# A change to a kernel

A Trainium2 kernel in raw Bass. Each change is traced through the code before it is run; then its result is given, and at the end why.

## The inputs

From the reference program:

~~~python
kernel_name = 'mk_lm_tower_d1_tok_ids2048_r4_351864'
~~~

The reference program's inputs, by name, type and shape:

~~~text
x: int32 [1, 2048]
L0_tok_emb_table: float32 [128, 512]
L0_tok_norm_weight: float32 [512]
L0_tok_proj_weight: float32 [512, 512]
L0_attn_Wq: float32 [16, 512, 32]
L0_attn_bq: float32 [16, 32]
L0_attn_Wk: float32 [16, 512, 32]
L0_attn_bk: float32 [16, 32]
L0_attn_Wv: float32 [16, 512, 32]
L0_attn_bv: float32 [16, 32]
L0_attn_Wo: float32 [512, 512]
L0_attn_bo: float32 [512]
L0_ffn_gate_w: float32 [512, 8]
L0_ffn_up_w: float32 [512, 2048]
L0_ffn_down_w: float32 [2048, 512]
L0_ffn_expert_weight: float32 [512, 512]
L0_ffn_ln_gamma: float32 [512]
L0_ffn_ln_beta: float32 [512]
~~~

## The kernel

This version passes the check below. Parts that the changes do not touch are left out, as marked.

~~~python
import concourse.bass as bass
from concourse import mybir
from contextlib import ExitStack
F32 = mybir.dt.float32
F16 = mybir.dt.float16
I32 = mybir.dt.int32
ALU = mybir.AluOpType
ACT = mybir.ActivationFunctionType
AX = mybir.AxisListType
ABSMAX = bass.bass_isa.ReduceOp.absmax
P = 128
SEQ = 2048
DM = 512
KC = DM // P
HEADS = 16
HD = DM // HEADS
INTER = 2048
IC = INTER // P
NEXP = 8
GT = 512
GROUPS = SEQ // GT
TILES = GT // P
HQ = HEADS // 4
UNITS = HQ * TILES
UBUF = 4
RING = 3
EXPERT_BANK = (0, 1, 0, 0)
# ... lines 28 to 33 stand in the diff
EPS_LN = 1e-5
def tower(nc, ids_col, emb, norm_w, proj_t, wq, wk, wv, bq, bk, bv, wo, bo, up, down, expert, gate, gamma, beta, out):
    ctx = ExitStack()
    with ctx:
        def sb(name, shape, dt):
            return ctx.enter_context(nc.sbuf_tensor(name, shape, dt))
        def sem(name):
            return ctx.enter_context(nc.semaphore(name))
        wo_hl = sb("wo_hl", [P, 2, KC, DM], F16)
        up_hl = sb("up_hl", [P, 2, KC, INTER], F16)
        ex_hl = sb("ex_hl", [P, 2, KC, DM], F16)
        dn_hl = sb("dn_hl", [P, 2, IC, DM], F16)
# ... lines 46 to 49 left out
        lnc = sb("lnc", [P, SEQ // P, P], F32)
        val = sb("val", [P, DM], F32)
        prob = sb("prob", [P, UBUF, 4, P], F32)
        probT = sb("probT", [P, 2, 4, GT], F32)
        yt_hl = sb("yt_hl", [P, 2, HQ, GT], F16)
        rawu = sb("rawu", [P, KC * INTER], F32)
        tokr = rawu[:, 0:1024].rearrange("p (b n) -> p b n", b=2)
        xrow = rawu[:, 1024:2048].rearrange("p (b n) -> p b n", b=2)
        h1 = rawu[:, 2048:4096].rearrange("p (j n) -> p j n", j=TILES)
        h1b = rawu[:, 4096:6144].rearrange("p (j n) -> p j n", j=TILES)
        xt_hl = rawu[:, 6144:8192].bitcast(F16).rearrange("p (a k t) -> p a k t", a=2, k=KC)
        rawd = sb("rawd", [P, IC * DM], F32)
# ... lines 62 to 65 left out
        sq_hl = rawd[:, 5120:5120 + RING * DM].bitcast(F16).rearrange("p (b a n) -> p b a n", b=RING, a=2)
        gam = rawd[:, 5120 + RING * DM:5120 + RING * DM + DM]
# ... lines 68 to 78 stand in the diff
        colT = pflat[:, 2 * DM:3 * DM].rearrange("p (k v) -> p k v", k=KC)
        kT = pflat[:, 3 * DM:4 * DM].rearrange("p (k v) -> p k v", k=KC)
# ... lines 81 to 87 stand in the diff
        identh = sflat[:, 3 * DM + 2 * P:3 * DM + 2 * P + P // 2].bitcast(F16)
        ident = sb("ident", [P, P], F32)
        tri = sb("tri", [P, P], F16)
        ones = sb("ones", [P, P], F16)
        lnb = sb("lnb", [P, 2], F32)
# ... lines 93 to 97 left out
        mxs = sb("mxs", [P, 4], F32)
# ... lines 99 to 103 left out
        inv = sb("inv", [P, 8], F32)
        scl = sb("scl", [P, 8], F32)
        kap = sb("kap", [P, 4], F32)
# ... lines 107 to 119 left out
        vex = sb("vex", [P, TILES], F32)
        rsx = sb("rsx", [P, TILES], F32)
# ... lines 122 to 128 left out
        SC, TK, VL, WO, EX, GA, UP, DN = range(8)
        KO, KE, KY = range(3)
        bank = [ctx.enter_context(nc.psum_tensor(f"bank{i}", [P, 512], F32)) for i in range(8)]
        psY, psU, psS, psT = bank[0:4], bank[4:6], bank[6], bank[7]
        ld = {n: sem("ld_" + n) for n in ("idc", "emb", "nw", "proj", "wq", "wk", "wv", "bqk", "bv", "bo",
                                          "wo", "up0", "up1", "up2", "up3", "gate", "ex", "dn", "gam")}
        s_iota, s_pool0, s_dve, s_act = sem("s_iota"), sem("s_pool0"), sem("s_dve"), sem("s_act")
        s_ohr, s_cnt, s_lnraw, s_unseen, s_lnc = (sem(n) for n in ("s_ohr", "s_cnt", "s_lnraw", "s_unseen", "s_lnc"))
# ... lines 137 to 143 stand in the diff
            "s_whi", "s_wlo", "s_uphi", "s_uplo", "s_dnhi", "s_dnlo"))
        s_scored, s_added, s_max, s_exp, s_rec, s_norm, s_trn, s_pt = (sem(n) for n in (
            "s_scored", "s_added", "s_max", "s_exp", "s_rec", "s_norm", "s_trn", "s_pt"))
        s_pv, s_yh, s_yl = sem("s_pv"), sem("s_yh"), sem("s_yl")
        s_tg, s_wo, s_tokr, s_h1, s_bn, s_agg, s_ve, s_rs, s_x, s_xt, s_xh, s_xl, s_h1b = (sem(n) for n in (
            "s_tg", "s_wo", "s_tokr", "s_h1", "s_bn", "s_agg", "s_ve", "s_rs", "s_x", "s_xt", "s_xh", "s_xl", "s_h1b"))
        s_gate, s_top, s_rout, s_up, s_relu, s_sq, s_sh, s_sl, s_dn, s_ex, s_moe = (sem(n) for n in (
# ... lines 151 to 154 left out
        def need(eng, s, value):
            if isinstance(value, int) and value <= 0:
                return
            eng.wait_ge(s, value)
# ... lines 159 to 162 left out
        def _(sp):
            for b in range(2):
                sp.sem_inc(s_out[b], 16)
            def load(dst, src, name):
                sp.dma_start(dst, src).then_inc(ld[name], 16)
            load(row, emb, "emb")
# ... lines 169 to 174 stand in the diff
            load(wk_sb, wk.rearrange("(k p) n -> p k n", p=P), "wk")
# ... lines 176 to 182 stand in the diff
            load(rawg[:, :, :], gate.rearrange("(k p) n -> p k n", p=P), "gate")
            load(rawd[:, :].rearrange("p (k n) -> p k n", k=IC), down.rearrange("(k p) n -> p k n", p=P), "dn")
# ... lines 185 to 196 left out
        def _(pool):
# ... lines 198 to 211 left out
            def rsqrt(dst, src, n):
                return nc.gpsimd.tensor_tensor(dst, src, half[:, 0:n], ALU.pow)
# ... lines 214 to 228 stand in the diff
            pool.wait_ge(s_ssw, 2)
            nc.gpsimd.partition_all_reduce(amw[:, :], ssw[:, :], P, ABSMAX).then_inc(s_amw, 1)
            pool.wait_ge(s_amw, 2)
            nc.gpsimd.tensor_tensor(am[:, WO:EX + 1], amw[:, :], root[:, 0:2], ALU.pow).then_inc(s_am, 1)
            for k in range(1, KC):
                up_low(k)
            pool.wait_ge(s_ssq, 4)
            nc.gpsimd.partition_all_reduce(ams[:, :], ssq[:, :], P, ABSMAX).then_inc(s_ams, 1)
            pool.wait_ge(s_ams, 1)
            nc.gpsimd.tensor_tensor(ams[:, 0:2], ams[:, 0:2], ams[:, 2:4], ALU.add).then_inc(s_ams, 1)
            pool.wait_ge(s_ams, 2)
# ... lines 240 to 254 stand in the diff
                pool.wait_ge(s_zn, g * TILES + j + 1)
                nc.gpsimd.tensor_tensor(y[:, j], y[:, j], gam, ALU.mult).then_inc(s_zg, 1)
# ... lines 257 to 263 stand in the diff
                row_plus_beta(j, 0)
            with pool.Fori(0, GROUPS - 1) as g:
# ... lines 266 to 278 left out
        def _(act):
            def copy(dst, src, scale=None):
                if scale is None:
                    return nc.scalar.copy(dst, src)
                return nc.scalar.activation(dst, src, ACT.Copy, scale=scale)
            act.wait_ge(s_rowT, 1)
# ... lines 285 to 327 stand in the diff
                act.wait_ge(ld["dn"], 16)
                nc.scalar.activation(dn_hl[:, 1, 4 * k:4 * k + 4].rearrange("p k n -> p (k n)"),
                                     rawd[:, k * 2048:(k + 1) * 2048], ACT.Square,
                                     accum_out=ssq[:, k:k + 1]).then_inc(s_ssq, 1)
            def exps(u, g):
                act.wait_ge(s_max, g * UNITS + u + 1)
                for h in range(4):
# ... lines 335 to 343 stand in the diff
                copy(probT[:, q % 2, :, j * P:(j + 1) * P],
                     ps[:, :].rearrange("p (h t) -> p h t", h=4)).then_inc(s_pt, 1)
            def evac_y(q, g):
                act.wait_ge(s_pv, g * HQ + q + 1)
                copy(yt_hl[:, 0, q], psT[:, :]).then_inc(s_yh, 1)
            def token_rows(j, g, ps=psS):
                act.wait_ge(s_tg, g * TILES + j + 1)
# ... lines 351 to 360 stand in the diff
                                     scale=2.0 ** -(XSHIFT + RSHIFT)).then_inc(s_relu, 1)
                act.wait_ge(s_relu, g * IC + i + 1)
# ... lines 363 to 368 left out
                copy(sq_hl[:, i % RING, 0], sqr[:, i % 2]).then_inc(s_sh, 1)
            def shared_norm(j, g):
                act.wait_ge(s_nb, g + 1)
# ... lines 372 to 402 stand in the diff
                    square(i, g)
# ... lines 404 to 408 left out
                evac_probs(UNITS - 1, g + 1)
# ... lines 410 to 420 stand in the diff
                square(i, GROUPS - 1)
        @block.vector
        def _(dve):
            chain = [0]
            def link(ins):
                chain[0] += 1
                ins.then_inc(s_dve, 1)
                dve.wait_ge(s_dve, chain[0])
            def largest(col, src, ax):
                return nc.vector.tensor_reduce(mx[:, col:col + 1], src, ax, ALU.max, apply_absolute_value=True)
# ... lines 431 to 434 left out
            def scales(a, b, n):
                dve.wait_ge(s_am, n)
                link(nc.vector.tensor_scalar(p2[:, a:b], am[:, a:b], 2.0 ** -100, 2.0 ** 100, ALU.max, ALU.min))
                link(nc.vector.tensor_scalar(p2[:, a:b].bitcast(I32), p2[:, a:b].bitcast(I32), 0x7F800000, None,
                                             ALU.bitwise_and))
                link(nc.vector.tensor_scalar(inv[:, a:b], p2[:, a:b], 2.0 ** -TOP, None, ALU.mult))
                link(nc.vector.tensor_scalar(scl[:, a:b].bitcast(I32), p2[:, a:b].bitcast(I32), 0x7F800000, None,
                                             ALU.bitwise_xor))
                link(nc.vector.tensor_scalar(scl[:, a:b], scl[:, a:b], 2.0 ** (TOP - 1), None, ALU.mult))
                nc.vector.tensor_scalar(p2[:, a:b], scl[:, a:b], 1.0, None, ALU.mult).then_inc(s_scl, 1)
# ... lines 445 to 455 left out
            nc.vector.tensor_scalar(stat[:, 0, 0:1], stat[:, 0, 3:4], 1.0 / DM, EPS_RMS, ALU.mult,
                                    ALU.add).then_inc(s_var0, 1)
            dve.wait_ge(ld["nw"], 16)
            dve.wait_ge(s_rs0, 1)
# ... lines 460 to 465 stand in the diff
            nc.vector.tensor_scalar(stat[:, 0, 1:2], stat[:, 0, 3:4], 1.0 / DM, EPS_RMS, ALU.mult,
                                    ALU.add).then_inc(s_var0, 1)
# ... lines 468 to 478 left out
            link(largest(TK, tok[:, :], AX.X))
# ... lines 480 to 504 stand in the diff
            nc.vector.tensor_tensor(val[:, :], psT[:, :], bv_sb, ALU.add).then_inc(s_vsum, 1)
            dve.wait_ge(s_vsum, 1)
            link(largest(VL, val[:, :], AX.X))
            dve.wait_ge(s_tab, 1)
# ... lines 509 to 532 stand in the diff
                link(nc.vector.tensor_scalar(kap[:, KY:KY + 1], kap[:, KY:KY + 1], kap[:, KY:KY + 1], inv[:, DN:DN + 1],
# ... lines 534 to 545 stand in the diff
                    prob[:, u % UBUF], ps[:, :].rearrange("p (h v) -> p h v", h=4), inv[:, SC:SC + 1],
                    lnc[:, bass.ds(tile, 1), :].broadcast_to([P, 4, P]), ALU.mult, ALU.add).then_inc(s_added, 1)
                dve.wait_ge(s_added, g * UNITS + u + 1)
                nc.vector.tensor_reduce(nmax[:, u % UBUF], prob[:, u % UBUF], AX.X, ALU.max, negate=True).then_inc(s_max, 1)
            def normalise(u, g):
                dve.wait_ge(s_exp, g * UNITS + u + 1)
                nc.vector.reciprocal(rinv[:, u % UBUF], rsum[:, u % UBUF]).then_inc(s_rec, 1)
                dve.wait_ge(s_rec, g * UNITS + u + 1)
                nc.vector.tensor_tensor(prob[:, u % UBUF], prob[:, u % UBUF],
                                        rinv[:, u % UBUF].unsqueeze(2).broadcast_to([P, 4, P]), ALU.mult).then_inc(s_norm, 1)
# ... lines 556 to 561 stand in the diff
                need(dve, s_h1b, g * TILES)
                nc.vector.scalar_tensor_tensor(h1[:, j], ps[:, :], kap[:, KO:KO + 1], tokr[:, j % 2], ALU.mult,
                                               ALU.add).then_inc(s_h1, 1)
                dve.wait_ge(s_h1, g * TILES + j + 1)
                nc.vector.bn_stats(bnx[:, j], h1[:, j]).then_inc(s_bn, 1)
                dve.wait_ge(s_bn, g * TILES + j + 1)
                carry_wait()
                nc.vector.bn_aggr(mvx[:, j], bnx[:, j]).then_inc(s_agg, 1)
                dve.wait_ge(s_agg, g * TILES + j + 1)
                nc.vector.tensor_scalar(vex[:, j:j + 1], mvx[:, j, 1:2], EPS_LN, 2.0 ** (-2 * XSHIFT), ALU.add,
                                        ALU.mult).then_inc(s_ve, 1)
            def layer_norm(j, g):
                dve.wait_ge(s_rs, g * TILES + j + 1)
                if j >= 2:
# ... lines 576 to 585 stand in the diff
                carry_wait()
# ... lines 587 to 620 left out
            def last_rows(j, g):
# ... lines 622 to 628 left out
                dve.wait_ge(s_out[j % 2], g * (8 * TILES) + (j // 2 + 1) * 16)
# ... lines 630 to 667 stand in the diff
                    if i > 0:
# ... lines 669 to 680 left out
                residual(1, g + 1)
# ... lines 682 to 698 stand in the diff
                low_square(i, GROUPS - 1)
# ... lines 700 to 704 left out
        def _(pe):
            mm = nc.tensor.matmul
            def split_product(dst, stat_hl, mov_hl, n, steps, start=True, stop=True):
                for k in range(steps):
                    for a, b in ((0, 0), (0, 1), (1, 0)):
                        last = mm(dst, stat_hl(a, k), mov_hl(b, k), start=start and k == 0 and a == b,
# ... lines 711 to 721 stand in the diff
                for k in range(KC):
# ... lines 723 to 734 left out
            for j in range(SEQ // P):
                c = slice((j % 8) * P, (j % 8 + 1) * P)
# ... lines 737 to 742 stand in the diff
            for i, w in enumerate((wq_sb, wk_sb)):
                pe.wait_ge(ld["wq" if i == 0 else "wk"], 16)
# ... lines 745 to 749 left out
            pe.wait_ge(ld["wv"], 16)
            for k in range(KC):
# ... lines 752 to 810 stand in the diff
                last.then_inc(s_tg, 1)
# ... lines 812 to 823 stand in the diff
                pe.wait_ge(s_tokr, (g + 1) * TILES)
# ... lines 825 to 845 left out
            def expert_product(j, g, ps=None):
# ... lines 847 to 853 left out
                split_product((ps or psU[EXPERT_BANK[j]])[:, :], lambda a, k: xt_hl[:, a, k, c], lambda b, k: ex_hl[:, b, k], DM,
                              KC).then_inc(s_ex, 1)
# ... lines 856 to 879 stand in the diff
                gate_logits(g)
# ... lines 881 to 897 left out
                down_tile(0, IC - 1, g).then_inc(s_dt, 1)
# ... lines 899 to 912 stand in the diff
                if i == 0:
                    pe.wait_ge(s_rout, GROUPS)
# ... lines 915 to 949 left out
~~~

## The check

Each version is built for the chip and then run in the instruction-level simulator with its race detector on. The run must end, and the outputs must be finite and agree with the reference within bounds. A version can fail by a data race, a semaphore race, a deadlock, NaN or inf, wrong values, a read of memory that it has not written, or a refusal by the build. The simulator fills memory that was never written with NaN and refuses most reads of bytes that still belong to an earlier tile. The race detector takes semaphore waits and drains, with what follows from them, as order. Queue order serves between TensorE's matmuls and transposes, except in the row-tile case below; on another engine it does not order a compute instruction's write after an earlier compute instruction's read, whatever the distance. It also counts as data races, when nothing orders them, two engines on one PSUM bank and 32-partition quadrant, reads included; two matmuls from different row tiles of one tiling mode into one bank and quadrant; and two Pool instructions in which different Q7 cores both read or both write the same 16 partitions, the cores being counted from each operand's start partition. A wait on an engine's compute instruction covers its earlier compute instructions. Most reads of SBUF or PSUM bytes last written under another tensor's name are refused, padding included.

## Change 1, to the kernel above

~~~diff
--- before.py
+++ after.py
@@ -28,6 +28,7 @@
 TOP = 14
 XSHIFT = 11
 RSHIFT = 17
+UP_SCALED, DN_SCALED = 2, 2
 TINY = 1e-18
 UNSEEN = 1e28
 EPS_RMS = 1e-6
@@ -68,11 +69,14 @@
         bet = rawd[:, 5120 + RING * DM + DM:5120 + RING * DM + 2 * DM]
         raww = yt_hl[:, :, :, :].rearrange("p a k n -> p (a k n)").bitcast(F32).rearrange("p (k n) -> p k n", k=KC)
         rawe = probT[:, 1]
+        probT0 = probT[:, 0].rearrange("p h t -> p (h t)").rearrange("p (b h t) -> p b h t", b=UBUF, h=4)
         wflat = dn_hl[:, :, :, :].rearrange("p a k n -> p (a k n)").bitcast(F32).rearrange("p (w k n) -> p w k n", w=4, k=KC)
         pj_sb, wq_sb, wk_sb, wv_sb = (wflat[:, i] for i in range(4))
         exf = ex_hl[:, :, :, :].rearrange("p a k n -> p (a k n)")
         ohr = exf[:, 0:2048].rearrange("p (j v) -> p j v", v=P)
-        unseen = exf[:, 2048:3072].bitcast(F32)
+        ohr_sum = exf[:, 2048:3072].rearrange("p (b n) -> p b n", b=2)
+        bv_sb = exf[:, 3072:4096].bitcast(F32)
+        unseen = probT[:, 0]
         pflat = prob[:, :, :, :].rearrange("p b j v -> p (b j v)")
         row = pflat[:, 0:DM]
         nrm = pflat[:, DM:2 * DM]
@@ -81,7 +85,6 @@
         tok = sb("tok", [P, DM], F32)
         sflat = sc_hl[:, :, :, :].rearrange("p a h v -> p (a h v)").bitcast(F32)
         bo_sb = sflat[:, 0:DM]
-        bv_sb = sflat[:, DM:2 * DM]
         qT = sflat[:, 2 * DM:3 * DM].rearrange("p (k v) -> p k v", k=KC)
         iota_v = sflat[:, 3 * DM:3 * DM + P]
         iota_vi = sflat[:, 3 * DM + P:3 * DM + 2 * P].bitcast(I32)
@@ -137,7 +140,7 @@
         s_var0, s_rs0, s_row, s_rowT, s_colT, s_proj, s_psb = (sem(n) for n in (
             "s_var0", "s_rs0", "s_row", "s_rowT", "s_colT", "s_proj", "s_psb"))
         s_qkv, s_qk, s_tab, s_ohT, s_oht = sem("s_qkv"), sem("s_qk"), sem("s_tab"), sem("s_ohT"), sem("s_oht")
-        s_vsum, s_ssq, s_ams, s_ssw, s_amw = (sem(n) for n in ("s_vsum", "s_ssq", "s_ams", "s_ssw", "s_amw"))
+        s_tsum, s_upsc, s_dnsc, s_vsum, s_ssq, s_ams, s_ssw, s_amw = (sem(n) for n in ("s_tsum", "s_upsc", "s_dnsc", "s_vsum", "s_ssq", "s_ams", "s_ssw", "s_amw"))
         s_mx, s_am, s_scl = sem("s_mx"), sem("s_am"), sem("s_scl")
         s_hi, s_lo, s_val = sem("s_hi"), sem("s_lo"), sem("s_val")
         s_whi, s_wlo, s_uphi, s_uplo, s_dnhi, s_dnlo = (sem(n) for n in (
@@ -169,6 +172,8 @@
             load(idc[:, :].bitcast(I32), ids_col, "idc")
             load(nrm, norm_w.partition_broadcast(P), "nw")
             load(pj_sb, proj_t.rearrange("(k p) n -> p k n", p=P), "proj")
+            for k in range(2):
+                load(rawu[:, k * INTER:(k + 1) * INTER], up[k * P:(k + 1) * P, :], f"up{k}")
             load(wq_sb, wq.rearrange("(k p) n -> p k n", p=P), "wq")
             load(bqk[:, 0], bq, "bqk")
             load(bqk[:, 1], bk, "bqk")
@@ -176,7 +181,7 @@
             load(wv_sb, wv.rearrange("(k p) n -> p k n", p=P), "wv")
             load(bv_sb, bv.partition_broadcast(P), "bv")
             load(bo_sb, bo.partition_broadcast(P), "bo")
-            for k in range(KC):
+            for k in range(2, KC):
                 load(rawu[:, k * INTER:(k + 1) * INTER], up[k * P:(k + 1) * P, :], f"up{k}")
             load(raww, wo.rearrange("(k p) n -> p k n", p=P), "wo")
             load(rawe, expert.rearrange("(k p) n -> p k n", p=P), "ex")
@@ -214,15 +219,26 @@
             def all_largest(dst, src, n):
                 pool.wait_ge(s_mx, n)
                 nc.gpsimd.partition_all_reduce(dst, src, P, ABSMAX).then_inc(s_am, 1)
-            for i in range(3):
+            def token_norm(i):
                 pool.wait_ge(s_var0, i + 1)
                 rsqrt(stat[:, 1, i:i + 1], stat[:, 0, i:i + 1], 1).then_inc(s_rs0, 1)
+            token_norm(0)
+            pool.wait_ge(s_ohr, 1)
+            tiles = [ohr[:, 4 * b:4 * b + 4, :].rearrange("p j v -> p (j v)") for b in range(3)]
+            nc.gpsimd.tensor_tensor(ohr_sum[:, 0], tiles[0], tiles[1], ALU.add).then_inc(s_tsum, 1)
+            pool.wait_ge(s_tsum, 1)
+            nc.gpsimd.tensor_tensor(ohr_sum[:, 1], ohr_sum[:, 0], tiles[2], ALU.add).then_inc(s_tsum, 1)
+            token_norm(1)
+            token_norm(2)
             all_largest(am[:, UP:UP + 1], mx[:, UP:UP + 1], 1)
             all_largest(am[:, SC:VL + 1], mx[:, SC:VL + 1], 2)
             def up_low(k):
+                raw = rawu[:, k * INTER:(k + 1) * INTER]
                 pool.wait_ge(s_uphi, k + 1)
-                nc.gpsimd.tensor_tensor(up_hl[:, 1, k], rawu[:, k * INTER:(k + 1) * INTER], up_hl[:, 0, k],
-                                        ALU.subtract).then_inc(s_uplo, 1)
+                if k >= UP_SCALED:
+                    nc.gpsimd.tensor_tensor(raw, raw, scl[:, UP:UP + 1].broadcast_to([P, INTER]), ALU.mult).then_inc(s_upsc, 1)
+                    pool.wait_ge(s_upsc, k - UP_SCALED + 1)
+                nc.gpsimd.tensor_tensor(up_hl[:, 1, k], raw, up_hl[:, 0, k], ALU.subtract).then_inc(s_uplo, 1)
             up_low(0)
             pool.wait_ge(s_mx, 3)
             nc.gpsimd.partition_all_reduce(am[:, GA:GA + 1], mx[:, GA:GA + 1], P, ABSMAX).then_inc(s_amw, 1)
@@ -240,15 +256,28 @@
             nc.gpsimd.tensor_tensor(ams[:, 0:1], ams[:, 0:1], ams[:, 1:2], ALU.add).then_inc(s_ams, 1)
             pool.wait_ge(s_ams, 3)
             nc.gpsimd.tensor_tensor(am[:, DN:DN + 1], ams[:, 0:1], root[:, 0:1], ALU.pow).then_inc(s_am, 1)
-            for k in range(4):
+            def down_low(k):
+                raw = rawd[:, k * 2048:(k + 1) * 2048]
                 pool.wait_ge(s_dnhi, k + 1)
-                nc.gpsimd.tensor_tensor(dn_hl[:, 1, 4 * k:4 * k + 4],
-                                        rawd[:, k * 2048:(k + 1) * 2048].rearrange("p (k n) -> p k n", k=4),
+                if k >= DN_SCALED:
+                    nc.gpsimd.tensor_tensor(raw, raw, scl[:, DN:DN + 1].broadcast_to([P, INTER]), ALU.mult).then_inc(s_dnsc, 1)
+                    pool.wait_ge(s_dnsc, k - DN_SCALED + 1)
+                nc.gpsimd.tensor_tensor(dn_hl[:, 1, 4 * k:4 * k + 4], raw.rearrange("p (k n) -> p k n", k=4),
                                         dn_hl[:, 0, 4 * k:4 * k + 4], ALU.subtract).then_inc(s_dnlo, 1)
+            def row_norm(j, g):
+                pool.wait_ge(s_ve, g * TILES + j + 1)
+                rsqrt(rsx[:, j:j + 1], vex[:, j:j + 1], 1).then_inc(s_rs, 1)
+            row_norm(0, 0)
+            down_low(0)
+            row_norm(1, 0)
+            down_low(1)
+            row_norm(2, 0)
+            down_low(2)
+            down_low(3)
+            row_norm(3, 0)
             def row_norms(g):
                 for j in range(TILES):
-                    pool.wait_ge(s_ve, g * TILES + j + 1)
-                    rsqrt(rsx[:, j:j + 1], vex[:, j:j + 1], 1).then_inc(s_rs, 1)
+                    row_norm(j, g)
             def row_plus_beta(j, g):
                 nc.gpsimd.tensor_tensor(h1b[:, j], h1[:, j], bet, ALU.add).then_inc(s_h1b, 1)
             def finish(j, g):
@@ -257,7 +286,6 @@
                 pool.wait_ge(s_zg, g * TILES + j + 1)
                 pool.wait_ge(s_out[j % 2], g * (8 * TILES) + (j // 2 + 1) * 16)
                 nc.gpsimd.tensor_tensor(fin[:, j % 2], y[:, j], h1b[:, j], ALU.add).then_inc(s_fin, 1)
-            row_norms(0)
             pool.wait_ge(ld["gam"], 32)
             pool.wait_ge(s_h1, TILES)
             for j in range(TILES):
@@ -285,43 +313,52 @@
             copy(colT, psS[:, :]).then_inc(s_colT, 1)
             act.wait_ge(s_proj, 1)
             copy(tok[:, :], psT[:, :]).then_inc(s_psb, 1)
-            def ln_counts(b, src):
-                dst = lnc[:, 4 * b:4 * b + 4, :].rearrange("p j v -> p (j v)")
+            def ln_counts(b):
                 act.wait_ge(s_cnt, b + 1)
-                nc.scalar.activation(dst, src[:, :], ACT.Ln, bias=lnb[:, 0:1]).then_inc(s_lnraw, 1)
+                nc.scalar.activation(lnc[:, 4 * b:4 * b + 4, :].rearrange("p j v -> p (j v)"), bank[b][:, :], ACT.Ln,
+                                     bias=lnb[:, 0:1]).then_inc(s_lnraw, 1)
+            def push_down(b):
                 act.wait_ge(s_lnraw, b + 1)
-                need(act, s_lnc, b)
-                nc.scalar.activation(unseen, dst, ACT.Relu, bias=lnb[:, 1:2], scale=-UNSEEN).then_inc(s_unseen, 1)
-            ln_counts(0, bank[0])
-            ln_counts(1, bank[1])
+                nc.scalar.activation(unseen[:, b], lnc[:, 4 * b:4 * b + 4, :].rearrange("p j v -> p (j v)"), ACT.Relu,
+                                     bias=lnb[:, 1:2], scale=-UNSEEN).then_inc(s_unseen, 1)
+            ln_counts(0)
+            ln_counts(1)
             for b in range(2):
                 act.wait_ge(s_ohT, b + 1)
                 copy(oht[:, b * 1024:(b + 1) * 1024], psU[b][:, :].bitcast(F16)).then_inc(s_oht, 1)
+            push_down(0)
             act.wait_ge(s_rowT, 2)
             copy(colT, psS[:, :]).then_inc(s_colT, 1)
-            for n, (w, l) in enumerate(((raww, "wo"), (rawe, "ex"))):
+            for b in range(2, GROUPS):
+                ln_counts(b)
+            for b in range(1, GROUPS):
+                push_down(b)
+            def row_squares(n, w, l):
                 act.wait_ge(ld[l], 16)
                 nc.scalar.activation(up_hl[:, 1, n], w.rearrange("p k n -> p (k n)"), ACT.Square,
                                      accum_out=ssw[:, n:n + 1]).then_inc(s_ssw, 1)
             def up_high(k):
                 act.wait_ge(s_scl, 1)
+                last = copy(up_hl[:, 0, k], rawu[:, k * INTER:(k + 1) * INTER], scl[:, UP:UP + 1])
+                if k >= UP_SCALED:
+                    last.then_inc(s_uphi, 1)
+            def up_scaled(k):
                 raw = rawu[:, k * INTER:(k + 1) * INTER]
-                copy(up_hl[:, 0, k], raw, scl[:, UP:UP + 1])
                 copy(raw, raw, scl[:, UP:UP + 1]).then_inc(s_uphi, 1)
-            for k in range(3):
-                up_high(k)
+            row_squares(0, raww, "wo")
+            up_high(0)
+            up_scaled(0)
             act.wait_ge(s_scl, 2)
             for j in range(4):
                 copy(sc_hl[:, 0].rearrange("p (c j) v -> p c j v", j=4)[:, :, j, :],
                      bank[j][:, :].rearrange("p (c v) -> p c v", v=P), scl[:, SC:SC + 1]).then_inc(s_hi, 1)
             copy(tk_hl[:, 0], tok[:, :], scl[:, TK:TK + 1]).then_inc(s_hi, 1)
-            ln_counts(2, psS)
-            ln_counts(3, psT)
+            row_squares(1, rawe, "ex")
             def output_high():
                 act.wait_ge(s_scl, 3)
                 copy(wo_hl[:, 0], raww, scl[:, WO:WO + 1]).then_inc(s_whi, 1)
             def expert_high():
-                act.wait_ge(s_lnc, 4)
+                act.wait_ge(s_vsum, 1)
                 copy(ex_hl[:, 0], rawe, scl[:, EX:EX + 1]).then_inc(s_whi, 1)
                 copy(gt_hl[:, 0], rawg[:, :, :], scl[:, GA:GA + 1]).then_inc(s_whi, 1)
             def down_squares(k):
@@ -335,9 +372,16 @@
                     last = nc.scalar.activation(prob[:, u % UBUF, h, :], prob[:, u % UBUF, h, :], ACT.Exp,
                                                 bias=nmax[:, u % UBUF, h:h + 1], accum_out=rsum[:, u % UBUF, h:h + 1])
                 last.then_inc(s_exp, 1)
-            def evac_probs(u, g, bank_of=None):
+            def evac_probs_alone(u):
+                act.wait_ge(s_trn, u + 1)
+                copy(probT0[:, u % UBUF], psU[u % 2][:, :].rearrange("p (h t) -> p h t", h=4)).then_inc(s_pt, 1)
+            def evac_y_alone(j):
+                act.wait_ge(s_pv, j + 1)
+                act.wait_ge(s_wlo, 1)
+                copy(yt_hl[:, 0, :, j * P:(j + 1) * P], (psT, psY[3])[j % 2][:, :].rearrange("p (q t) -> p q t", q=HQ)).then_inc(s_yh, 1)
+            def evac_probs(u, g):
                 q, j = u // TILES, u % TILES
-                ps = psT if bank_of is None else bank_of
+                ps = psT
                 act.wait_ge(s_trn, g * UNITS + u + 1)
                 if q >= 2 and j == 0:
                     act.wait_ge(s_pv, g * HQ + q - 1)
@@ -351,10 +395,10 @@
                 if j >= 2:
                     act.wait_ge(s_h1, g * TILES + j - 1)
                 copy(tokr[:, j % 2], ps[:, :], inv[:, TK:TK + 1]).then_inc(s_tokr, 1)
-            def split_x(j, g, b):
+            def split_x(j, g, ps):
                 act.wait_ge(s_xt, g * TILES + j + 1)
                 copy(xt_hl[:, 0, :, j * P:(j + 1) * P],
-                     psU[b][:, :].rearrange("p (k t) -> p k t", k=KC)).then_inc(s_xh, 1)
+                     ps[:, :].rearrange("p (k t) -> p k t", k=KC)).then_inc(s_xh, 1)
             def square(i, g):
                 act.wait_ge(s_up, g * IC + i + 1)
                 nc.scalar.activation(relu[:, i % 2], psU[i % 2][:, :], ACT.Relu,
@@ -372,31 +416,36 @@
                 nc.scalar.activation(y[:, j], y[:, j], ACT.Identity, scale=rsy[:, j:j + 1],
                                      bias=nbias[:, j:j + 1]).then_inc(s_zn, 1)
             exps(0, 0)
-            up_high(3)
             exps(1, 0)
             for u in range(UNITS):
                 if u < UNITS - 2:
                     exps(u + 2, 0)
-                if u == 4:
-                    act.wait_ge(s_wlo, 3)
-                if u % TILES == 0 and u > 0:
-                    evac_y(u // TILES - 1, 0)
-                evac_probs(u, 0, psU[u % 2])
+                evac_probs_alone(u)
+                j, step = u // HQ - 1, u % HQ
+                if step == 0 and j >= 1:
+                    act.wait_ge(s_uplo, KC)
+                    split_x(j - 1, 0, psS)
+                if step == 0 and j >= 0:
+                    evac_y_alone(j)
+                if step == 2 and j >= 0:
+                    act.wait_ge(s_uplo, 1)
+                    token_rows(j, 0)
                 if u == 0:
+                    up_high(1)
+                if u == 1:
                     output_high()
-                if u == 1:
+                if u == 2:
+                    up_scaled(1)
+                if u in (3, 4):
+                    up_high(u - 1)
+                if u == 5:
                     expert_high()
-                if u in (5, 6, 7, 8):
-                    down_squares(u - 5)
-            evac_y(HQ - 1, 0)
-            act.wait_ge(s_uplo, KC)
-            for j in range(3):
-                token_rows(j, 0, psY[j % 2])
-            split_x(0, 0, 1)
-            token_rows(3, 0, psY[1])
-            split_x(1, 0, 1)
-            split_x(2, 0, 1)
-            split_x(3, 0, 0)
+                if u in (6, 7, 8, 9):
+                    down_squares(u - 6)
+            evac_y_alone(TILES - 1)
+            split_x(TILES - 2, 0, psS)
+            token_rows(TILES - 1, 0)
+            split_x(TILES - 1, 0, psU[0])
             act.wait_ge(s_dnlo, 4)
             with act.Fori(0, GROUPS - 1) as g:
                 for i in range(IC):
@@ -410,11 +459,11 @@
                 evac_y(HQ - 1, g + 1)
                 for j in range(3):
                     token_rows(j, g + 1)
-                split_x(0, g + 1, 1)
+                split_x(0, g + 1, psU[1])
                 token_rows(3, g + 1)
-                split_x(1, g + 1, 1)
-                split_x(2, g + 1, 1)
-                split_x(3, g + 1, 0)
+                split_x(1, g + 1, psU[1])
+                split_x(2, g + 1, psU[1])
+                split_x(3, g + 1, psU[0])
                 for j in range(TILES):
                     shared_norm(j, g)
             for i in range(IC):
@@ -460,6 +509,12 @@
             nc.vector.scalar_tensor_tensor(row, row, stat[:, 1, 0:1], nrm, ALU.mult, ALU.mult).then_inc(s_row, 1)
             nc.vector.tensor_tensor(ohr, iota_v.unsqueeze(1).broadcast_to([P, SEQ // P, P]),
                                     tmpc2[:, :].unsqueeze(2).broadcast_to([P, SEQ // P, P]), ALU.is_equal).then_inc(s_ohr, 1)
+            def up_largest(k):
+                dve.wait_ge(ld[f"up{k}"], 16)
+                link(nc.vector.tensor_reduce(mxs[:, k:k + 1], rawu[:, k * INTER:(k + 1) * INTER], AX.X, ALU.max,
+                                             apply_absolute_value=True))
+            up_largest(0)
+            up_largest(1)
             dve.wait_ge(s_psb, 1)
             link(nc.vector.tensor_tensor_reduce(out=nrm, in0=tok[:, :], in1=tok[:, :], scale=1.0, scalar=0.0,
                                                 op0=ALU.mult, op1=ALU.add, accum_out=stat[:, 0, 3:4]))
@@ -480,25 +535,24 @@
             def counts_done(b):
                 lb = lnc[:, 4 * b:4 * b + 4, :].rearrange("p j v -> p (j v)")
                 dve.wait_ge(s_unseen, b + 1)
-                nc.vector.tensor_tensor(lb, lb, unseen, ALU.subtract).then_inc(s_lnc, 1)
+                nc.vector.tensor_tensor(lb, lb, unseen[:, b], ALU.subtract).then_inc(s_lnc, 1)
             counts_done(0)
-            counts_done(1)
-            for k in range(KC):
-                dve.wait_ge(ld[f"up{k}"], 16)
-                link(nc.vector.tensor_reduce(mxs[:, k:k + 1], rawu[:, k * INTER:(k + 1) * INTER], AX.X, ALU.max,
-                                             apply_absolute_value=True))
-            largest(UP, mxs[:, :], AX.X).then_inc(s_mx, 1)
-            dve.wait_ge(s_mx, 1)
             dve.wait_ge(ld["bqk"], 32)
             dve.wait_ge(s_qkv, 1)
             for m in range(KC):
                 last = nc.vector.tensor_scalar(qT[:, m], psU[0][:, m * P:(m + 1) * P], bqk[:, 0, m:m + 1], float(HD) ** -0.5,
                                                ALU.add, ALU.mult)
             last.then_inc(s_qk, 1)
+            up_largest(2)
             dve.wait_ge(s_qkv, 2)
             for m in range(KC):
                 last = nc.vector.tensor_scalar(kT[:, m], psU[1][:, m * P:(m + 1) * P], bqk[:, 1, m:m + 1], None, ALU.add)
             last.then_inc(s_qk, 1)
+            up_largest(3)
+            largest(UP, mxs[:, :], AX.X).then_inc(s_mx, 1)
+            dve.wait_ge(s_mx, 1)
+            for b in range(1, GROUPS):
+                counts_done(b)
             scales(UP, UP + 1, 1)
             dve.wait_ge(s_qkv, 3)
             dve.wait_ge(ld["bv"], 16)
@@ -509,24 +563,24 @@
             for j in range(4):
                 link(nc.vector.tensor_reduce(mxs[:, j:j + 1], bank[j][:, :], AX.X, ALU.max, apply_absolute_value=True))
             largest(SC, mxs[:, :], AX.X).then_inc(s_mx, 1)
+            scales(SC, VL + 1, 2)
             dve.wait_ge(ld["gate"], 16)
             largest(GA, rawg[:, :, :], AX.XY).then_inc(s_mx, 1)
-            scales(SC, VL + 1, 2)
             nc.vector.tensor_scalar(val[:, :], val[:, :], scl[:, VL:VL + 1], None, ALU.mult).then_inc(s_val, 1)
             for j in range(4):
                 low(sc_hl[:, 1].rearrange("p (c j) v -> p c j v", j=4)[:, :, j, :],
                     bank[j][:, :].rearrange("p (c v) -> p c v", v=P),
                     sc_hl[:, 0].rearrange("p (c j) v -> p c j v", j=4)[:, :, j, :], SC, s_hi, s_lo, j + 1)
             low(tk_hl[:, 1], tok[:, :], tk_hl[:, 0], TK, s_hi, s_lo, 5)
-            counts_done(2)
-            counts_done(3)
             def output_low():
                 low(wo_hl[:, 1], raww, wo_hl[:, 0], WO, s_whi, s_wlo, 1)
             def expert_low():
                 low(ex_hl[:, 1], rawe, ex_hl[:, 0], EX, s_whi, s_wlo, 2)
                 low(gt_hl[:, 1], rawg[:, :, :], gt_hl[:, 0], GA, s_whi, s_wlo, 3)
-            def undo_factors():
-                link(nc.vector.tensor_scalar(kap[:, KO:KO + 1], inv[:, VL:VL + 1], inv[:, WO:WO + 1], None, ALU.mult))
+            def undo_factors(which):
+                if which == KO:
+                    link(nc.vector.tensor_scalar(kap[:, KO:KO + 1], inv[:, VL:VL + 1], inv[:, WO:WO + 1], None, ALU.mult))
+                    return
                 link(nc.vector.tensor_scalar(kap[:, KE:KE + 1], inv[:, GA:GA + 1], inv[:, EX:EX + 1],
                                              2.0 ** (-2 * XSHIFT), ALU.mult, ALU.mult))
                 link(nc.vector.tensor_scalar(kap[:, KY:KY + 1], inv[:, UP:UP + 1], 2.0 ** RSHIFT, None, ALU.mult))
@@ -534,12 +588,15 @@
                                              ALU.mult, ALU.mult))
             def down_high(k):
                 raw = rawd[:, k * 2048:(k + 1) * 2048].rearrange("p (k n) -> p k n", k=4)
-                nc.vector.tensor_scalar(dn_hl[:, 0, 4 * k:4 * k + 4], raw, scl[:, DN:DN + 1], None, ALU.mult)
-                nc.vector.tensor_scalar(raw, raw, scl[:, DN:DN + 1], None, ALU.mult).then_inc(s_dnhi, 1)
+                last = nc.vector.tensor_scalar(dn_hl[:, 0, 4 * k:4 * k + 4], raw, scl[:, DN:DN + 1], None, ALU.mult)
+                if k < DN_SCALED:
+                    last = nc.vector.tensor_scalar(raw, raw, scl[:, DN:DN + 1], None, ALU.mult)
+                last.then_inc(s_dnhi, 1)
             def carry_wait():
                 nc.vector.tensor_copy(carrier[:, :], half[:, 0:1])
-            def bias_and_max(u, g, ps=psS):
-                tile = g * TILES + u % TILES
+            def bias_and_max(u, g, ps=psS, tile=None):
+                if tile is None:
+                    tile = g * TILES + u % TILES
                 dve.wait_ge(s_scored, g * UNITS + u + 1)
                 need(dve, s_trn, g * UNITS + u + 1 - UBUF)
                 nc.vector.scalar_tensor_tensor(
@@ -556,6 +613,11 @@
             def low_y(q, g):
                 dve.wait_ge(s_yh, g * HQ + q + 1)
                 nc.vector.tensor_tensor(yt_hl[:, 1, q], psT[:, :], yt_hl[:, 0, q], ALU.subtract).then_inc(s_yl, 1)
+            def low_y_alone(j):
+                dve.wait_ge(s_yh, j + 1)
+                t = slice(j * P, (j + 1) * P)
+                nc.vector.tensor_tensor(yt_hl[:, 1, :, t], (psT, psY[3])[j % 2][:, :].rearrange("p (q t) -> p q t", q=HQ),
+                                        yt_hl[:, 0, :, t], ALU.subtract).then_inc(s_yl, 1)
             def residual(j, g, ps=psT):
                 dve.wait_ge(s_wo, g * TILES + j + 1)
                 dve.wait_ge(s_tokr, g * TILES + j + 1)
@@ -576,10 +638,10 @@
                     dve.wait_ge(s_xt, g * TILES + j - 1)
                 nc.vector.tensor_scalar(xrow[:, j % 2], h1[:, j], mvx[:, j, 0:1], rsx[:, j:j + 1], ALU.subtract,
                                         ALU.mult).then_inc(s_x, 1)
-            def low_x(j, g, b):
+            def low_x(j, g, ps):
                 dve.wait_ge(s_xh, g * TILES + j + 1)
                 c = slice(j * P, (j + 1) * P)
-                nc.vector.tensor_tensor(xt_hl[:, 1, :, c], psU[b][:, :].rearrange("p (k t) -> p k t", k=KC),
+                nc.vector.tensor_tensor(xt_hl[:, 1, :, c], ps[:, :].rearrange("p (k t) -> p k t", k=KC),
                                         xt_hl[:, 0, :, c], ALU.subtract).then_inc(s_xl, 1)
             def routing(g):
                 dve.wait_ge(s_gate, g + 1)
@@ -630,38 +692,39 @@
                 nc.vector.scalar_tensor_tensor(fin[:, j % 2], y[:, j], rsy[:, j:j + 1], h1b[:, j], ALU.mult,
                                                ALU.add).then_inc(s_fin, 1)
             for u in range(3):
-                bias_and_max(u, 0, psY[u])
+                bias_and_max(u, 0, psY[u % 2], u // HQ)
             for u in range(UNITS):
                 normalise(u, 0)
                 if u < UNITS - 3:
-                    bias_and_max(u + 3, 0, psY[(u + 3) % 4])
-                if u % TILES == 0 and u > 0:
-                    low_y(u // TILES - 1, 0)
+                    bias_and_max(u + 3, 0, psY[(u + 3) % 2], (u + 3) // HQ)
+                j, step = u // HQ - 1, u % HQ
+                if step == 0 and j >= 1:
+                    low_x(j - 1, 0, psS)
+                if step == 1 and j >= 0:
+                    low_y_alone(j)
                 if u == 0:
                     scales(WO, GA + 1, 3)
+                if u == 1:
+                    undo_factors(KO)
                 if u == 2:
                     output_low()
-                if u == 3:
+                if u == 6:
                     expert_low()
-                if u == 11:
+                if step == 2 and j >= 0:
+                    dve.wait_ge(s_uplo, 2)
+                    residual(j, 0, psY[2])
+                if step == 3 and j >= 0:
+                    layer_norm(j, 0)
+                if u == 10:
                     scales(DN, DN + 1, 4)
-                if u in (11, 12, 13, 14):
-                    down_high(u - 11)
-            low_y(HQ - 1, 0)
-            undo_factors()
-            dve.wait_ge(s_uplo, KC)
-            residual(0, 0, psY[2])
-            residual(1, 0, psY[3])
-            layer_norm(0, 0)
-            residual(2, 0, psY[2])
-            low_x(0, 0, 1)
-            layer_norm(1, 0)
-            residual(3, 0, psY[3])
-            low_x(1, 0, 1)
-            layer_norm(2, 0)
-            layer_norm(3, 0)
-            low_x(2, 0, 1)
-            low_x(3, 0, 0)
+                if u in (10, 11, 12, 13):
+                    down_high(u - 10)
+            low_y_alone(TILES - 1)
+            low_x(TILES - 2, 0, psS)
+            residual(TILES - 1, 0, psY[2])
+            undo_factors(KE)
+            layer_norm(TILES - 1, 0)
+            low_x(TILES - 1, 0, psU[0])
             with dve.Fori(0, GROUPS - 1) as g:
                 routing(g)
                 for i in range(IC):
@@ -682,17 +745,17 @@
                 layer_norm(0, g + 1)
                 shared_rows(1, g)
                 residual(2, g + 1)
-                low_x(0, g + 1, 1)
+                low_x(0, g + 1, psU[1])
                 layer_norm(1, g + 1)
                 shared_rows(2, g)
                 residual(3, g + 1)
-                low_x(1, g + 1, 1)
+                low_x(1, g + 1, psU[1])
                 layer_norm(2, g + 1)
                 layer_norm(3, g + 1)
                 expert_rows(3, g)
-                low_x(2, g + 1, 1)
+                low_x(2, g + 1, psU[1])
                 shared_rows(3, g)
-                low_x(3, g + 1, 0)
+                low_x(3, g + 1, psU[0])
                 shared_norm(g)
             routing(GROUPS - 1)
             for i in range(IC):
@@ -711,11 +774,14 @@
                                   stop=stop and k == steps - 1 and a == 1)
                 return last
             def counts(b, dst):
-                for j in range(4 * b, 4 * b + 4):
-                    c = slice((j % 4) * P, (j % 4 + 1) * P)
-                    for i in range(j):
-                        mm(dst[:, c], ones[:, :], ohr[:, i, :], start=i == 0, stop=False)
-                    last = mm(dst[:, c], tri[:, :], ohr[:, j, :], start=j == 0, stop=True)
+                before = [ohr[:, i, :] for i in range(4)] if b == 1 else [] if b == 0 else [
+                    ohr_sum[:, b - 2, i * P:(i + 1) * P] for i in range(4)]
+                for j in range(4):
+                    c = slice(j * P, (j + 1) * P)
+                    earlier = before + [ohr[:, 4 * b + i, :] for i in range(j)]
+                    for n, rows in enumerate(earlier):
+                        mm(dst[:, c], ones[:, :], rows, start=n == 0, stop=False)
+                    last = mm(dst[:, c], tri[:, :], ohr[:, 4 * b + j, :], start=not earlier, stop=True)
                 last.then_inc(s_cnt, 1)
             def token_columns(n):
                 pe.wait_ge(s_row, n + 1)
@@ -737,6 +803,9 @@
                 last = nc.tensor.transpose(psU[j // 8][:, :].bitcast(F16)[:, c], ohr[:, j, :], identh)
                 if j % 8 == 7:
                     last.then_inc(s_ohT, 1)
+            for b in range(2, GROUPS):
+                pe.wait_ge(s_tsum, b - 1)
+                counts(b, bank[b])
             token_columns(1)
             pe.wait_ge(s_colT, 2)
             pe.wait_ge(s_oht, 2)
@@ -752,59 +821,62 @@
                 last = mm(psT[:, :], colT[:, k], wv_sb[:, k], start=k == 0, stop=k == KC - 1)
             last.then_inc(s_qkv, 1)
             pe.wait_ge(s_qk, 2)
-            pe.wait_ge(s_unseen, 2)
+            pe.wait_ge(s_lnraw, GROUPS)
             for c in range(KC):
                 for j in range(4):
                     r = slice(HD * j, HD * (j + 1))
                     last = mm(bank[j][:, c * P:(c + 1) * P], qT[r, c, :], kT[r, c, :], start=True, stop=True)
             last.then_inc(s_tab, 1)
-            counts(2, psS)
-            pe.wait_ge(s_vsum, 1)
-            counts(3, psT)
-            def score(u, g, ps=psS, banks=1):
-                q, j = u // TILES, u % TILES
-                need(pe, s_added, g * UNITS + u + 1 - banks)
-                if u == 0:
-                    need(pe, s_tokr, g * TILES)
-                t = bass.ds(g * GT + j * P, P)
+            def table_rows(ps, t, q):
                 for a in range(2):
                     last = mm(ps[:, :], oht[:, t], sc_hl[:, a, 4 * q:4 * q + 4, :].rearrange("p h v -> p (h v)"),
                               start=a == 0, stop=a == 1)
                 last.then_inc(s_scored, 1)
-            def transpose_probs(u, g, alone=False):
-                ps = psU[u % 2] if alone else psT
-                pe.wait_ge(s_norm, g * UNITS + u + 1)
-                if alone:
-                    need(pe, s_pt, u - 1)
-                else:
-                    need(pe, s_pt, g * UNITS + u)
-                    if u % TILES == 0 and u > 0:
-                        pe.wait_ge(s_yl, g * HQ + u // TILES)
-                    if u == 0:
-                        need(pe, s_h1, g * TILES)
+            def score(u, g):
+                q, j = u // TILES, u % TILES
+                need(pe, s_added, g * UNITS + u)
+                if u == 0:
+                    need(pe, s_tokr, g * TILES)
+                table_rows(psS, bass.ds(g * GT + j * P, P), q)
+            def score_alone(u):
+                j, q = u // HQ, u % HQ
+                need(pe, s_added, u - 1)
+                table_rows(psY[u % 2], slice(j * P, (j + 1) * P), q)
+            def probs_transposed(ps, u):
                 for h in range(4):
                     last = nc.tensor.transpose(ps[:, h * P:(h + 1) * P], prob[:, u % UBUF, h, :], ident[:, :])
                 last.then_inc(s_trn, 1)
-            def attend(q, g, alone=False):
+            def transpose_probs(u, g):
+                pe.wait_ge(s_norm, g * UNITS + u + 1)
+                need(pe, s_pt, g * UNITS + u)
+                if u % TILES == 0 and u > 0:
+                    pe.wait_ge(s_yl, g * HQ + u // TILES)
+                if u == 0:
+                    need(pe, s_h1, g * TILES)
+                probs_transposed(psT, u)
+            def transpose_probs_alone(u):
+                pe.wait_ge(s_norm, u + 1)
+                need(pe, s_pt, u - 1)
+                probs_transposed(psU[u % 2], u)
+            def attend(q, g):
                 pe.wait_ge(s_pt, g * UNITS + (q + 1) * TILES)
-                if alone:
-                    need(pe, s_yl, q)
                 for h in range(4):
                     c = (4 * q + h) * HD
                     last = mm(psT[HD * h:HD * (h + 1), :], val[:, c:c + HD], probT[:, q % 2, h, :],
                               start=True, stop=True)
                 last.then_inc(s_pv, 1)
-            def attention_out(j, g, alone=False):
-                psK, psO = (psY[j % 2], psY[2 + j % 2]) if alone else (psS, psT)
-                if alone:
-                    pe.wait_ge(s_yl, HQ)
-                    need(pe, s_h1, j - 1)
-                elif j == 0:
-                    pe.wait_ge(s_yl, (g + 1) * HQ)
-                    pe.wait_ge(s_added, (g + 1) * UNITS)
-                else:
-                    pe.wait_ge(s_tokr, g * TILES + j)
-                    pe.wait_ge(s_h1, g * TILES + j)
+            def attend_alone(u):
+                j, q = u // HQ, u % HQ
+                pe.wait_ge(s_pt, u + 1)
+                if q == 0:
+                    need(pe, s_yl, j - 1)
+                for h in range(4):
+                    c = (4 * q + h) * HD
+                    last = mm((psT, psY[3])[j % 2][HD * h:HD * (h + 1), q * P:(q + 1) * P], val[:, c:c + HD],
+                              probT0[:, u % UBUF, h, :], start=True, stop=True)
+                if q == HQ - 1:
+                    last.then_inc(s_pv, 1)
+            def output_rows(j, g, psK, psO):
                 t = bass.ds(g * GT + j * P, P)
                 for a in range(2):
                     last = mm(psK[:, :], oht[:, t], tk_hl[:, a], start=a == 0, stop=a == 1)
@@ -812,12 +884,24 @@
                 c = slice(j * P, (j + 1) * P)
                 split_product(psO[:, :], lambda a, k: yt_hl[:, a, k, c], lambda b, k: wo_hl[:, b, k], DM,
                               KC).then_inc(s_wo, 1)
-            def transpose_rows(j, g, b, bank_free):
+            def attention_out(j, g):
+                if j == 0:
+                    pe.wait_ge(s_yl, (g + 1) * HQ)
+                    pe.wait_ge(s_added, (g + 1) * UNITS)
+                else:
+                    pe.wait_ge(s_tokr, g * TILES + j)
+                    pe.wait_ge(s_h1, g * TILES + j)
+                output_rows(j, g, psS, psT)
+            def attention_out_alone(j):
+                pe.wait_ge(s_yl, j + 1)
+                need(pe, s_xl, j)
+                need(pe, s_h1, j)
+                output_rows(j, 0, psS, psY[2])
+            def transpose_rows(j, g, ps, bank_free):
                 pe.wait_ge(s_x, g * TILES + j + 1)
-                if bank_free is not None:
-                    need(pe, *bank_free)
+                pe.wait_ge(*bank_free)
                 for k in range(KC):
-                    last = nc.tensor.transpose(psU[b][:, k * P:(k + 1) * P], xrow[:, j % 2, k * P:(k + 1) * P],
+                    last = nc.tensor.transpose(ps[:, k * P:(k + 1) * P], xrow[:, j % 2, k * P:(k + 1) * P],
                                                ident[:, :])
                 last.then_inc(s_xt, 1)
             def gate_logits(g):
@@ -856,24 +940,24 @@
             pe.wait_ge(s_lo, 5)
             pe.wait_ge(s_val, 1)
             for u in range(3):
-                score(u, 0, psY[u], 4)
+                score_alone(u)
             for u in range(UNITS):
                 if u < UNITS - 3:
-                    score(u + 3, 0, psY[(u + 3) % 4], 4)
-                if u == 2:
-                    pe.wait_ge(s_unseen, 4)
-                transpose_probs(u, 0, True)
-                if u % TILES == 0 and u > 0:
-                    attend(u // TILES - 1, 0, True)
-            attend(HQ - 1, 0, True)
+                    score_alone(u + 3)
+                transpose_probs_alone(u)
+                if u > 0:
+                    attend_alone(u - 1)
+                j, step = u // HQ - 1, u % HQ
+                if step == 1 and j >= 0:
+                    if j == 0:
+                        pe.wait_ge(s_wlo, 1)
+                    attention_out_alone(j)
+                if step == 3 and j >= 0:
+                    transpose_rows(j, 0, psS, (s_tokr, j + 1))
+            attend_alone(UNITS - 1)
+            attention_out_alone(TILES - 1)
+            transpose_rows(TILES - 1, 0, psU[0], (s_pt, UNITS))
             pe.wait_ge(s_wlo, 3)
-            for j in range(3):
-                attention_out(j, 0, True)
-            transpose_rows(0, 0, 1, None)
-            attention_out(3, 0, True)
-            transpose_rows(1, 0, 1, (s_xl, 1))
-            transpose_rows(2, 0, 1, (s_xl, 2))
-            transpose_rows(3, 0, 0, None)
             pe.wait_ge(s_uplo, KC)
             pe.wait_ge(s_dnlo, 4)
             with pe.Fori(0, GROUPS - 1) as g:
@@ -899,14 +983,14 @@
                 attention_out(1, g + 1)
                 down_tile(1, IC - 1, g).then_inc(s_dt, 1)
                 attention_out(2, g + 1)
-                transpose_rows(0, g + 1, 1, (s_moe, g * TILES + 2))
+                transpose_rows(0, g + 1, psU[1], (s_moe, g * TILES + 2))
                 down_tile(2, IC - 1, g).then_inc(s_dt, 1)
                 attention_out(3, g + 1)
-                transpose_rows(1, g + 1, 1, (s_xl, g * TILES + TILES + 1))
+                transpose_rows(1, g + 1, psU[1], (s_xl, g * TILES + TILES + 1))
                 expert_product(3, g)
-                transpose_rows(2, g + 1, 1, (s_xl, g * TILES + TILES + 2))
+                transpose_rows(2, g + 1, psU[1], (s_xl, g * TILES + TILES + 2))
                 down_tile(3, IC - 1, g).then_inc(s_dt, 1)
-                transpose_rows(3, g + 1, 0, (s_moe, g * TILES + 4))
+                transpose_rows(3, g + 1, psU[0], (s_moe, g * TILES + 4))
             gate_logits(GROUPS - 1)
             for i in range(IC):
                 up_chunk(i, GROUPS - 1)
~~~

### Trace

1. Hunks in the diff's order.
- Constants `UP_SCALED`, `DN_SCALED` = 2.
- Views: `probT0` and `unseen` on `probT[:, 0]`; `ohr_sum` and `bv_sb` in `ex_hl`; `bv_sb` leaves `sc_hl`.
- Semaphores `s_tsum`, `s_upsc`, `s_dnsc`.
- SP: up0 and up1 load earlier.
- Pool: `ohr_sum` adds; `up_low` and `down_low` scale raw for k >= 2; row norms interleave with `down_low`.
- ACT: `ln_counts`/`push_down` split; up copies spread over u; evacuations per token tile.
- DVE: maxima moved; `low_y_alone`, residual, layer norm and `low_x` inside the first group's u loop.
- PE: counts 2 and 3 in banks 2 and 3; `score_alone` on banks 0 and 1; `attend_alone` on banks 7 and 3; output rows on banks 6 and 2; row transposes on bank 6, the last on bank 4.

2. Views. `probT[:, 0]` holds 4*512 = 2048 fp32, and `probT0` needs 4*4*128 = 2048. `unseen[:, b]` takes 512 for each b in 0..3. `exf` has 4096 F16: ohr 0:2048, ohr_sum 2048:3072, bv 3072:4096 (512 fp32). The ranges are disjoint.

3. Do the sums count every earlier tile? `ohr_sum[:, 0]` adds tiles j 0..3 and 4..7, and `ohr_sum[:, 1]` adds 8..11. Counts b=2 takes slot 0 and b=3 takes slot 1. PE waits for `s_tsum` >= 1, then >= 2. Entries are small integers, so the counts stay right.

4. May ACT overwrite `ohr` in `expert_high`? `ln_counts(3)` waited for `s_cnt` >= 4, which follows PE's last reads and, through `s_tsum`, Pool's adds. The `bv_sb` half is overwritten by DVE after its own `s_vsum` wait. Both are ordered.

5. May the score table overwrite banks 0 to 3? `pe.wait_ge(s_lnraw, GROUPS)` requires all four Ln reads. `unseen` is overwritten by `evac_probs_alone`, which waits for `s_trn`, after `s_norm`, after all `counts_done` on DVE. That order holds.

6. Up weights. ACT raises `s_uphi` to 1 at `up_scaled(0)`, 2 at u=2, 3 at u=3 and 4 at u=4. Pool's `up_low(1..3)` waits for 2, 3 and 4. `row_squares(1)` writes scratch `up_hl[:, 1, 1]` before `up_scaled(1)`, so Pool's later write follows it. Pool's in-place multiply is followed by an `s_upsc` wait for 1 and then 2. `tokr` waits for `s_uplo` 1, `h1` for 2, `xt_hl` for KC; these match the raw pieces that they overlay.

7. The first-group tile pipeline needs a progress check. Pool's printed order is `up_low(1..3)`, then `pool.wait_ge(s_ssq, 4)`, then the `ams` steps, the `am[:, DN]` pow, and only then `row_norm(0, 0)`, which is what raises `s_rs` to 1. Question: can `s_ssq` reach 4 before anything on ACT depends on `s_rs`?

8. ACT issues `down_squares(u - 6)` for u in (6, 7, 8, 9), each adding 1 to `s_ssq`. After u=6 the value is 1, after u=7 it is 2, and 4 requires the end of u=9.

9. DVE by hand. Before the loop, `bias_and_max` 0, 1, 2 give `s_max` = 3. At u=4, j=0 and step=0. At u=5, `low_y_alone(0)`. At u=6, after `s_uplo` >= 2, `residual(0)` brings `s_ve` to 1. At u=7: `normalise(7)`, then `bias_and_max(10)` with `s_max` = 11, then step 3 and j=0 give `layer_norm(0, 0)`. Its first line is `dve.wait_ge(s_rs, g * TILES + j + 1)`, so DVE waits for `s_rs` >= 1. It has not reached `bias_and_max(11)`, which stands at u=8.

10. PE by hand. At u=7 it issues `score_alone(10)`, `transpose_probs_alone(7)` (`s_trn` = 8) and `attend_alone(6)`, then `transpose_rows(0, 0, psS, ...)`, whose first line waits for `s_x` >= 1. Only DVE's `layer_norm(0)` raises that. `transpose_probs_alone(8)`, the ninth `s_trn`, is behind this wait.

11. ACT by hand. u=6 and u=7 can finish: `exps(8)` and `exps(9)` need `s_max` 9 and 10, the evacuations need `s_trn` 7 and 8, and `token_rows(0)` needs `s_tg` 1 from PE's u=5. That leaves `s_ssq` = 2. At u=8, `exps(10)` needs `s_max` 11, which is present. Next, `evac_probs_alone(8)` runs `act.wait_ge(s_trn, u + 1)`, i.e. >= 9, while the value is 8. ACT stops there, ahead of `down_squares(2)`.

12. Could another path release the ring? The next ACT line, `split_x(0, 0, psS)`, needs `s_xt` 1 from the same blocked PE transpose. At u=9, `exps(11)` would need `s_max` 12, again behind DVE's `layer_norm(0)`. Pool cannot reach `row_norm(0, 0)` with `s_ssq` = 2. An earlier printed `s_rs` increment does not exist: the one `then_inc(s_rs, 1)` is inside `row_norm`. The four increments of `s_ssq` that the unchanged wait for 4 needs come from `down_squares`, and `row_squares` increments `s_ssw`. The Trainium skill's overview says that each engine has its own instruction stream, synchronised through semaphores; a blocked wait on one stream is not passed by its later compute.

13. The ring is therefore: Pool waits on ACT (`s_ssq` 4), ACT on PE (`s_trn` 9), PE on DVE (`s_x` 1), DVE on Pool (`s_rs` 1). It contains no timing-dependent arm.

14. Remaining places. Bank 3 as the odd attention bank no longer meets scores, which use banks 0 and 1. Bank 6 passes from token rows to the row transpose after `s_tokr` j+1, and back after `s_xl` j. `down_low` for k >= 2 mirrors `up_low`, with `s_dnsc` waits of 1 and 2. Tile totals entering the group loop stay at 4 for `s_pv`, `s_yh` and `s_yl`. Nothing here fails sooner.

15. Weighing: the buffer moves close, but the four-engine ring in the first group is met on every schedule, before any output is stored. The forecast is a hang at u=7 to 8 of the first group.

Verdict before the run: it deadlocks (chance of passing: 3 in 100).

### Result

The version deadlocked.

~~~text
DeadlockException: Deadlock detected!
simulate(): machine quiescent with 21 timeline(s) still parked — deadlock:
  core 0 I-1255: parked on SemWait { wait: SyncWait { sync_type: semaphore, id: 178, ant_name: Some("s_rs"), wait_mode: sem_ge_imm, wait_value: Some(1), wait_reg: None }, receive_overhead_ns: 7 }
  core 0 I-178: parked on SemWait { wait: SyncWait { sync_type: semaphore, id: 144, ant_name: Some("s_ssq"), wait_mode: sem_ge_imm, wait_value: Some(4), wait_reg: None }, receive_overhead_ns: 35 }
[cut]
~~~

## Trying a fix

Steps 7 to 13 hold: I-1255 is parked on `s_rs` at 1, I-178 on `s_ssq` at 4; the rest is cut. A repair must let Pool issue `row_norm(0, 0)` before its `s_ssq` wait, once `up_low(3)` is done. That keeps the squares and tile pipeline in place.

~~~diff
--- before.py
+++ after.py
@@ -249,4 +249,8 @@
             for k in range(1, KC):
                 up_low(k)
+            def row_norm(j, g):
+                pool.wait_ge(s_ve, g * TILES + j + 1)
+                rsqrt(rsx[:, j:j + 1], vex[:, j:j + 1], 1).then_inc(s_rs, 1)
+            row_norm(0, 0)
             pool.wait_ge(s_ssq, 4)
             nc.gpsimd.partition_all_reduce(ams[:, :], ssq[:, :], P, ABSMAX).then_inc(s_ams, 1)
@@ -265,8 +269,4 @@
                 nc.gpsimd.tensor_tensor(dn_hl[:, 1, 4 * k:4 * k + 4], raw.rearrange("p (k n) -> p k n", k=4),
                                         dn_hl[:, 0, 4 * k:4 * k + 4], ALU.subtract).then_inc(s_dnlo, 1)
-            def row_norm(j, g):
-                pool.wait_ge(s_ve, g * TILES + j + 1)
-                rsqrt(rsx[:, j:j + 1], vex[:, j:j + 1], 1).then_inc(s_rs, 1)
-            row_norm(0, 0)
             down_low(0)
             row_norm(1, 0)
~~~

`residual(0)` needs only `s_uplo` 2, so `s_ve` reaches 1 while `s_ssq` is still short. `s_rs` 1 then frees DVE, PE and ACT, and `s_ssq` reaches 4 at u=9, before DVE's `scales(DN, DN + 1, 4)` at u=10. `row_norm(1, 0)` needs `down_high(0)` from u=10, ahead of `layer_norm(1)` at u=11. Counts stay the same. The remaining risk is a race or a bank handover into the group loop that the hang hid. Chance of passing: 84 in 100.

The patched version passed the check.

The run confirms that the ring is gone; the patched version was not run on a chip. The patch cures it and gives up no overlap: `s_ssq` could not reach 4 without this norm. "A repair must" is false: running all four `down_squares` by the end of ACT's u=7 would also serve. "needs only `s_uplo` 2" omits the waits of `residual` on `s_wo` and `s_tokr`. "Steps 7 to 13 hold" passes over a slip in step 12, which does not touch the ring and is named below.

## Why change 1 failed

In the starting kernel DVE ran every `layer_norm` after its u loop, so the squares finished before any norm was needed.

The rule comes from the code's wait order, with the Trainium skill's overview: each engine has its own instruction stream, synchronised only by semaphores. Its hang guide names unsatisfiable waits as a cause, so a chip would hang too (not run).

The trace in hindsight. The forecast was right, and steps 7 to 13 decided it. Step 12 has one slip: "the next ACT line, `split_x(0, 0, psS)`". After `evac_probs_alone(8)` comes `act.wait_ge(s_uplo, KC)`, and `split_x` follows it. Pool's four `up_low` calls need `s_uphi` up to 4, which ACT gives at u = 4, so that wait is met and the ring stands. The result settles that no other path releases the ring. The pass of the patched version supports steps 2 to 6 and 14 in the simulator, since it keeps those views, banks and counts.

To carry over. When a consumer such as `layer_norm` is moved into an earlier loop, check that its producer does not sit behind a wait whose remaining increments, on whatever engine, cannot come until that consumer has run.
